# Hand-off of the masked diagonal blocks to DRAM: which DMA queue carries the S and R halves, and the waits around it

A Trainium2 kernel in raw Bass, reviewed for correctness before it was run.

## The reference

~~~python
import numpy as np
import jax
import jax.numpy as jnp
def _softmax(x, axis=-1):
    return jax.nn.softmax(x, axis=axis)
def _gelu(x):
    return jax.nn.gelu(x, approximate=True)
def _silu(x):
    return jax.nn.silu(x)
def _sigmoid(x):
    return jax.nn.sigmoid(x)
def _layernorm(x, axis=-1, eps=1e-05):
    m = jnp.mean(x, axis=axis, keepdims=True)
    v = jnp.var(x, axis=axis, keepdims=True)
    return (x - m) / jnp.sqrt(v + eps)
def _scatter_add(tgt, idx, src, axis=0):
    return tgt.at[idx].add(src)
def _segment_sum(src, seg, n):
    return jax.ops.segment_sum(src, seg, n)
kernel_name = 'mk_prb_d1_jaxref_r8_8d8976'
def setup_inputs(seed: int=0):
    np.random.seed(seed)
    _w = jnp.asarray
    def _L0_attn_setup():
        import jax, jax.numpy as jnp
        import numpy as np
        B, T, DM, H, DH = (4, 256, 128, 16, 64)
        DI = H * DH
        CLIP = 1.0
        LN_EPS = 1e-05
        key = jax.random.key(seed)
        ks = jax.random.split(key, 9)
        def xav(k, shape):
            lim = float(np.sqrt(6.0 / (shape[0] + shape[1])))
            return jax.random.uniform(k, shape, jnp.float32, -lim, lim)
        def kai(k, shape):
            lim = float(1.0 / np.sqrt(shape[1]))
            return jax.random.uniform(k, shape, jnp.float32, -lim, lim)
        return {'x': jax.random.normal(ks[0], (B, T, DM), jnp.float32), 'Wq': xav(ks[1], (DI, DM)), 'Wk': xav(ks[2], (DI, DM)), 'Wv': xav(ks[3], (DI, DM)), 'Wa': kai(ks[4], (DI, DM)), 'ba': jnp.full((DI,), 3.0, jnp.float32), 'Wb': kai(ks[5], (H, DM)), 'bb': jnp.zeros((H,), jnp.float32), 'Wg': kai(ks[6], (H, DM)), 'bg': jnp.zeros((H,), jnp.float32), 'WaR': kai(ks[7], (DI, DM)), 'baR': jnp.full((DI,), 3.0, jnp.float32), 'Wo': xav(ks[8], (DM, DI)), 'ln_w': jnp.ones((DM,), jnp.float32), 'ln_b': jnp.zeros((DM,), jnp.float32)}
    _L0_attn_in = _L0_attn_setup()
    def _L0_ffn_setup():
        import jax, jax.numpy as jnp
        import numpy as np
        D_IN, D_HID = (128, 512)
        def _ternary(key, shape):
            return jax.random.randint(key, shape, -1, 2).astype(jnp.float32)
        def _tlin(x, w, s):
            return jnp.einsum('bsi,oi->bso', x, w) * s
        key = jax.random.key(seed)
        ks = jax.random.split(key, 12)
        inv = lambda fan: 1.0 / np.sqrt(fan).astype(np.float32)
        return {'x': jax.random.normal(ks[0], (4, 256, D_IN), dtype=jnp.float32), 'w1_w': _ternary(ks[1], (D_HID, D_IN)), 'w1_s': jax.random.uniform(ks[2], (D_HID,), dtype=jnp.float32) * inv(D_IN), 'w2_w': _ternary(ks[3], (D_HID, D_IN)), 'w2_s': jax.random.uniform(ks[4], (D_HID,), dtype=jnp.float32) * inv(D_IN), 'h1_w': _ternary(ks[5], (D_HID, D_HID)), 'h1_s': jax.random.uniform(ks[6], (D_HID,), dtype=jnp.float32) * inv(D_HID), 'h2_w': _ternary(ks[7], (D_HID, D_HID)), 'h2_s': jax.random.uniform(ks[8], (D_HID,), dtype=jnp.float32) * inv(D_HID), 'w3_w': _ternary(ks[9], (D_IN, D_HID)), 'w3_s': jax.random.uniform(ks[10], (D_IN,), dtype=jnp.float32) * inv(D_HID)}
    _L0_ffn_in = _L0_ffn_setup()
    _d = {'L0_attn_x': _L0_attn_in['x'], 'L0_attn_Wq': _L0_attn_in['Wq'], 'L0_attn_Wk': _L0_attn_in['Wk'], 'L0_attn_Wv': _L0_attn_in['Wv'], 'L0_attn_Wa': _L0_attn_in['Wa'], 'L0_attn_ba': _L0_attn_in['ba'], 'L0_attn_Wb': _L0_attn_in['Wb'], 'L0_attn_bb': _L0_attn_in['bb'], 'L0_attn_Wg': _L0_attn_in['Wg'], 'L0_attn_bg': _L0_attn_in['bg'], 'L0_attn_WaR': _L0_attn_in['WaR'], 'L0_attn_baR': _L0_attn_in['baR'], 'L0_attn_Wo': _L0_attn_in['Wo'], 'L0_attn_ln_w': _L0_attn_in['ln_w'], 'L0_attn_ln_b': _L0_attn_in['ln_b'], 'L0_ffn_w1_w': _L0_ffn_in['w1_w'], 'L0_ffn_w1_s': _L0_ffn_in['w1_s'], 'L0_ffn_w2_w': _L0_ffn_in['w2_w'], 'L0_ffn_w2_s': _L0_ffn_in['w2_s'], 'L0_ffn_h1_w': _L0_ffn_in['h1_w'], 'L0_ffn_h1_s': _L0_ffn_in['h1_s'], 'L0_ffn_h2_w': _L0_ffn_in['h2_w'], 'L0_ffn_h2_s': _L0_ffn_in['h2_s'], 'L0_ffn_w3_w': _L0_ffn_in['w3_w'], 'L0_ffn_w3_s': _L0_ffn_in['w3_s']}
    _x0 = _d['L0_attn_x']
    _d['L0_attn_x'] = jax.random.normal(jax.random.fold_in(jax.random.key(seed), 1), (16, 256, 128), dtype=_x0.dtype)
    del _x0
    return _d
def reference(L0_attn_x, L0_attn_Wq, L0_attn_Wk, L0_attn_Wv, L0_attn_Wa, L0_attn_ba, L0_attn_Wb, L0_attn_bb, L0_attn_Wg, L0_attn_bg, L0_attn_WaR, L0_attn_baR, L0_attn_Wo, L0_attn_ln_w, L0_attn_ln_b, L0_ffn_w1_w, L0_ffn_w1_s, L0_ffn_w2_w, L0_ffn_w2_s, L0_ffn_h1_w, L0_ffn_h1_s, L0_ffn_h2_w, L0_ffn_h2_s, L0_ffn_w3_w, L0_ffn_w3_s):
    def _L0_attn_ref(x, Wq, Wk, Wv, Wa, ba, Wb, bb, Wg, bg, WaR, baR, Wo, ln_w, ln_b):
        import jax, jax.numpy as jnp
        import numpy as np
        B, T, DM, H, DH = (4, 256, 128, 16, 64)
        DI = H * DH
        CLIP = 1.0
        LN_EPS = 1e-05
        Bs, Ts, _ = x.shape
        residual = x
        mu = jnp.mean(x, -1, keepdims=True)
        var = jnp.mean((x - mu) ** 2, -1, keepdims=True)
        xn = (x - mu) / jnp.sqrt(var + LN_EPS) * ln_w + ln_b
        q = (xn @ Wq.T).reshape(Bs, Ts, H, DH)
        k = (xn @ Wk.T).reshape(Bs, Ts, H, DH)
        v = (xn @ Wv.T).reshape(Bs, Ts, H, DH)
        alpha = jax.nn.sigmoid(xn @ Wa.T + ba).reshape(Bs, Ts, H, DH)
        aR = jax.nn.sigmoid(xn @ WaR.T + baR).reshape(Bs, Ts, H, DH)
        beta = jax.nn.sigmoid(xn @ Wb.T + bb)
        gamma = jax.nn.sigmoid(xn @ Wg.T + bg)
        tm = lambda a: jnp.moveaxis(a, 1, 0)
        xs = (tm(q), tm(k), tm(v), tm(alpha), tm(aR), tm(beta), tm(gamma))
        S0 = jnp.zeros((Bs, H, DH, DH), x.dtype)
        def step(carry, inp):
            S, R = carry
            q_t, k_t, v_t, a_t, aR_t, b_t, g_t = inp
            kn = k_t / jnp.maximum(jnp.linalg.norm(k_t, axis=-1, keepdims=True), 1e-12)
            pred = jnp.einsum('bhji,bhj->bhi', S, kn)
            r = jnp.clip(v_t - pred, -CLIP, CLIP)
            S = a_t[..., None] * S
            kp = jnp.einsum('bhd,bhde->bhe', kn, S)
            S = S + b_t[..., None, None] * kn[..., None] * (v_t - kp)[..., None, :]
            o = jnp.einsum('bhji,bhj->bhi', S, q_t)
            R = aR_t[..., None] * R
            kpR = jnp.einsum('bhd,bhde->bhe', kn, R)
            R = R + g_t[..., None, None] * kn[..., None] * (r - kpR)[..., None, :]
            o = o + jnp.einsum('bhji,bhj->bhi', R, q_t)
            return ((S, R), o)
        _, os = jax.lax.scan(step, (S0, S0), xs)
        out = jnp.moveaxis(os, 0, 1).reshape(Bs, Ts, DI) @ Wo.T
        return out + residual
    def _L0_ffn_ref(x, w1_w, w1_s, w2_w, w2_s, h1_w, h1_s, h2_w, h2_s, w3_w, w3_s):
        import jax, jax.numpy as jnp
        import numpy as np
        D_IN, D_HID = (128, 512)
        def _ternary(key, shape):
            return jax.random.randint(key, shape, -1, 2).astype(jnp.float32)
        def _tlin(x, w, s):
            return jnp.einsum('bsi,oi->bso', x, w) * s
        h = jax.nn.silu(_tlin(x, w1_w, w1_s)) * _tlin(x, w2_w, w2_s)
        h = jax.nn.gelu(_tlin(h, h1_w, h1_s), approximate=False)
        h = jax.nn.gelu(_tlin(h, h2_w, h2_s), approximate=False)
        return _tlin(h, w3_w, w3_s)
    x = L0_attn_x
    xn = _layernorm(x, axis=-1)
    x = x + _L0_attn_ref(xn, L0_attn_Wq, L0_attn_Wk, L0_attn_Wv, L0_attn_Wa, L0_attn_ba, L0_attn_Wb, L0_attn_bb, L0_attn_Wg, L0_attn_bg, L0_attn_WaR, L0_attn_baR, L0_attn_Wo, L0_attn_ln_w, L0_attn_ln_b) + _L0_ffn_ref(xn, L0_ffn_w1_w, L0_ffn_w1_s, L0_ffn_w2_w, L0_ffn_w2_s, L0_ffn_h1_w, L0_ffn_h1_s, L0_ffn_h2_w, L0_ffn_h2_s, L0_ffn_w3_w, L0_ffn_w3_s)
    return x
_drawn_inputs = setup_inputs
def setup_inputs(seed=0):
    import zlib
    import numpy as np
    out = dict(_drawn_inputs(seed))
    spreads = {'L0_attn_ba': (3.0, 0.2),
     'L0_attn_bb': (0.0, 0.1),
     'L0_attn_bg': (0.0, 0.1),
     'L0_attn_baR': (3.0, 0.2),
     'L0_attn_ln_w': (1.0, 0.2),
     'L0_attn_ln_b': (0.0, 0.1)}
    factors = {}
    for name, (base, spread) in spreads.items():
        noise = np.random.default_rng([zlib.crc32(name.encode()), seed]).standard_normal(out[name].shape)
        drawn = base * np.exp(spread * noise) if base else spread * noise
        out[name] = jnp.asarray(drawn.astype(out[name].dtype))
    for name, factor in factors.items():
        out[name] = (out[name] * factor).astype(out[name].dtype)
    return out
~~~

## The kernel before

This version failed with a semaphore race:

~~~text
SemaphoreRace: Activation (I-55844) increments semaphore 173:n_out from 8064 to 8080 and is not ordered after SP (I-1891)'s wait for it >= 8064, which can be met by SP (I-1886) (incremented it to 7952), SP (I-1887) (incremented it to 7968), SP (I-1888) (incremented it to 7984), SP (I-1889) (incremented it to 8000), Activation (I-55800) (incremented it to 8016), Activation (I-55801) (incremented it to 8032), Activation (I-55802) (incremented it to 8048), Activation (I-55803) (incremented it to 8064) and also by SP (I-1887) (incremented it to 7968), SP (I-1888) (incremented it to 7984), SP (I-1889) (incremented it to 8000), Activation (I-55800) (incremented it to 8016), Activation (I-55801) (incremented it to 8032), Activation (I-55802) (incremented it to 8048), Activation (I-55803) (incremented it to 8064) and this update: on hardware the wait may pass after either.
~~~

Parts that the change does not touch are left out, as marked.

~~~python
import math
from contextlib import ExitStack
import numpy as np
import concourse.bass as bass
from concourse import mybir
F32 = mybir.dt.float32
I32 = mybir.dt.int32
ALU = mybir.AluOpType
ACT = mybir.ActivationFunctionType
AX = mybir.AxisListType
P = 128
B, T, DM = 16, 256, 128
H, DH = 16, 64
DI = H * DH
HID = 512
NBLK = B * T // P
QD = H // 4
NQ = B * QD
LAST = NQ - 1
C = 64
NCH = T // C
SUB = 32
MID = SUB // 2 - 1
BASE = 16
NM = 2 * NCH * 2
RING = 4
EPS = 1e-5
NORM_MIN2 = 1e-24
NORM_SHIFT = 20
EXP_MAX = 180.0
FFN_TOK = 512
GROUPS = B * T // FFN_TOK
LANE_STEPS = 2 * (BASE - 1) + 1
OPS = 6
WCOLS = 5 * 256
KF_S, QF_S, KP_S, KF_R, QF_R = range(5)
M_ID, M_BD, M_TRI, M_Z0, M_Z1 = 0, 128, 256, 448, 480
NCONST = 512
SEMAPHORES = {
# ... lines 40 to 51 left out
    "x_zeroed": "x_dram holds zeros",
    "w_loaded": "projection weights", "wo_loaded": "rows of Wo", "beta_in": "beta and gamma of the quad on all partitions (2 DMAs)",
    "k_ps": "k in PSUM", "q_ps": "q in PSUM", "a_ps": "S's decay gate in PSUM", "n2_ps": "squared norms", "r_ps": "R's decay gate in PSUM",
    "v_ps": "v in PSUM, tokens on partitions", "k_sq": "squares of k", "q_sb": "q in SBUF", "ea_sb": "exp(-z) of S", "er_sb": "exp(-z) of R",
# ... lines 56 to 62 left out
    "kend": "k decayed to the chunk's end", "kT_ps": "turned in PSUM (2)", "kT_sb": "turned in SBUF (2)",
    "pr_ps": "products in PSUM (6 a quad)", "pr_sb": "masked in SBUF (6 a quad)",
    "n_out": "N's diagonal blocks in DRAM (8 DMAs a quad)", "n_in": "one block a lane (2 DMAs)",
    "lane_step": "GpSimd's steps of the substitution (LANE_STEPS a quad)",
    "x_out": "inverses of 16 in DRAM (2 DMAs)", "x_in": "on their blocks (4 DMAs)", "zt": "turned",
    "nx0": "N X in PSUM, level 0", "p0_sb": "negated in SBUF", "zd0": "times Z in PSUM", "z0": "Z's 32-blocks complete",
# ... lines 69 to 88 left out
def delta_rule_layer(nc, x, win, woT, wbg_in, bbg_in, nb_in, lnw, lnb,
                     w1T, w2T, h1T, h2T, w3T, s1, s2, sh1, sh2, s3, consts, out):
    ctx = ExitStack()
    with ctx:
        def sb(name, cols, dt=F32, rows=P):
            return ctx.enter_context(nc.sbuf_tensor(name, [rows, cols], dt))
        bank = [ctx.enter_context(nc.psum_tensor(f"bank{i}", [P, 512], F32)) for i in range(8)]
        s = {name: ctx.enter_context(nc.semaphore(name)) for name in SEMAPHORES}
# ... lines 97 to 109 left out
        with ExitStack() as pa:
            def sa(name, cols):
                return pa.enter_context(nc.sbuf_tensor(name, [P, cols], F32))
# ... lines 113 to 130 left out
        with ExitStack() as pb:
            def sbb(name, cols, rows=P):
                return pb.enter_context(nc.sbuf_tensor(name, [rows, cols], F32))
            def ring(name, n, cols):
                return [sbb(f"{name}{i}", cols) for i in range(n)]
            wt = sbb("wt", WCOLS)
            wo = ring("wo", 2, 2 * DM)
# ... lines 138 to 155 left out
            KQF = ring("KQF", RING, 5 * 2 * (T - C))
# ... lines 157 to 159 left out
            AS = ring("AS", 3, NCH * 2 * 3 * C)
            AR = ring("AR", 3, NCH * 2 * 2 * C)
# ... lines 162 to 165 left out
            XF = sbb("XF", NM * C)
# ... lines 167 to 179 left out
        n_dram = nc.dram_tensor("n_dram", (2, 4, NM, SUB, SUB), F32).ap()
        x_dram = nc.dram_tensor("x_dram", (2, 4, NM, SUB, SUB), F32).ap()
        beta_dram = nc.dram_tensor("beta_dram", (2 * H, B * T), F32).ap()
        acc_dram = nc.dram_tensor("acc_dram", (P, B * T), F32).ap()
        PA0, PA1, PR0, PR1, IV, SB, RB, OB = bank
        hd = [slice(h * DH, (h + 1) * DH) for h in range(2)]
        def kqf(n, kind, p, c):
            o = (kind * 2 + p) * (T - C) + (c - 1) * C
            return KQF[n % RING][:, o:o + C]
        def prod(n, y, c, p, kind):
            o = ((c * 2 + p) * (3 - y) + kind) * C
            return (AS, AR)[y][n % 3][:, o:o + C]
        def zf(n, y, c, p):
            m = y * 2 * NCH + c * 2 + p
            return Zf[n % 2][:, m * C:(m + 1) * C]
        def pc(t, p):
            return t[:, p * DH:(p + 1) * DH]
        def on(n):
            return 0 <= n <= LAST
        def need(eng, name, value):
            if value > 0:
                eng.wait_ge(s[name], value)
        @block.sync
        def _(sp):
            sp.dma_start(xa[:, :].rearrange("p (n m) -> p n m", n=NBLK), x.rearrange("(n p) m -> p n m", p=P)).then_inc(s["ld_x"], 16)
            sp.dma_start(cst[:, :], consts).then_inc(s["ld_const"], 16)
            sp.dma_start(lnp[:, 0:1], lnw).then_inc(s["ld_small"], 16)
            sp.dma_start(lnp[:, 1:2], lnb).then_inc(s["ld_small"], 16)
            sp.dma_start(wbg[:, :], wbg_in).then_inc(s["ld_small"], 16)
            sp.dma_start(bbg[0:2 * H, :], bbg_in).then_inc(s["ld_small"], 16)
            sp.dma_start(nba[:, :], nb_in).then_inc(s["ld_small"], 16)
            sp.dma_start(w1[:, :], w1T).then_inc(s["ld_ffn"], 16)
            sp.dma_start(w2[:, :], w2T).then_inc(s["ld_ffn"], 16)
            sp.dma_start(v3(hw1[:, :], 4), h1T.rearrange("(k p) n -> p k n", p=P)).then_inc(s["ld_ffn"], 16)
            sp.dma_start(v3(hw2[:, :], 4), h2T.rearrange("(k p) n -> p k n", p=P)).then_inc(s["ld_ffn"], 16)
            sp.dma_start(v3(w3[:, :], 4), w3T.rearrange("(k p) n -> p k n", p=P)).then_inc(s["ld_ffn"], 16)
            for i, w in enumerate((s1, s2, sh1, sh2)):
                sp.dma_start(sc[:, 4 * i:4 * i + 4], w).then_inc(s["ld_ffn"], 16)
            sp.dma_start(s3b[:, :], s3.partition_broadcast(P)).then_inc(s["ld_ffn"], 16)
            sp.wait_ge(s["bg_ready"], 8)
            sp.dma_start(beta_dram, btab[0:2 * H, :]).then_inc(s["bg_out"], 16)
            sp.wait_ge(s["ffn_added"], GROUPS + 1)
            sp.dma_start(acc_dram, acc[:, :]).then_inc(s["acc_out"], 16)
            sp.wait_ge(s["bg_out"], 16)
            sp.wait_ge(s["ready"], 2)
            sp.dma_start(x_dram.rearrange("r e m a b -> (r e m) (a b)"), XF[:, :]).then_inc(s["x_zeroed"], 16)
            def load_weights(n):
                need(sp, "v_ps", n)
                sp.dma_start(wt[:, :], win[(n % QD) * P:(n % QD + 1) * P, :]).then_inc(s["w_loaded"], 16)
            def load_beta(n):
                need(sp, "kb", n)
                for h in range(2):
                    src = beta_dram.rearrange("(g h r) t -> g h r t", g=QD, h=2)[n % QD, h][:, (n // QD) * T:(n // QD + 1) * T]
                    sp.dma_start(v3(beta[hd[h], :], 4), src.partition_broadcast(DH)).then_inc(s["beta_in"], 16)
            def load_wo(n):
                need(sp, "out_ps", n - 1)
                sp.dma_start(v3(wo[n % 2][:, :], 2), woT[(n % QD) * 2 * P:(n % QD + 1) * 2 * P, :].rearrange("(p r) m -> r p m", p=2)).then_inc(s["wo_loaded"], 16)
            def lanes_out(n):
                need(sp, "lane_step", (n + 1) * LANE_STEPS)
                need(sp, "x_in", (n - 1) * 4 * 16)
                if n == 0:
                    sp.wait_ge(s["x_zeroed"], 16)
                half_lanes = 4 * NM
                for j in range(2):
                    blk = slice(j * BASE, (j + 1) * BASE)
                    sp.dma_start(x_dram[n % 2].rearrange("e m a b -> (e m) a b")[:, blk, blk],
                                 v3(lane_x[j * half_lanes:(j + 1) * half_lanes, :], BASE)).then_inc(s["x_out"], 16)
                need(sp, "x_out", (n + 1) * 2 * 16)
                need(sp, "nx0", n)
                need(sp, "zt", n)
                for e in range(4):
                    i = e % 2
                    sp.dma_start(v3(XF[e * SUB:(e + 1) * SUB, :], NM)[:, :, i * SUB:(i + 1) * SUB],
                                 x_dram[n % 2, e].rearrange("m a b -> a m b")).then_inc(s["x_in"], 16)
            def blocks_out(n):
                need(sp, "pr_sb", OPS * n + NCH)
                need(sp, "n_in", (n - 1) * 2 * 16)
                for e in range(4):
                    quad, cols = slice(e * SUB, (e + 1) * SUB), slice(e % 2 * SUB, (e % 2 + 1) * SUB)
                    src = AS[n % 3][quad, :].rearrange("p (m k t) -> p m k t", m=2 * NCH, t=C)[:, :, 0, cols]
                    sp.dma_start(n_dram[n % 2, e, 0:2 * NCH].rearrange("m s t -> s m t"), src).then_inc(s["n_out"], 16)
            def lanes_in(n):
                need(sp, "n_out", (n + 1) * 8 * 16)
                need(sp, "lane_step", n * LANE_STEPS)
                half_lanes = 4 * NM
                for j in range(2):
                    blk = slice(j * BASE, (j + 1) * BASE)
                    sp.dma_start(v3(lane_n[j * half_lanes:(j + 1) * half_lanes, :], BASE),
                                 n_dram[n % 2].rearrange("e m s t -> (e m) s t")[:, blk, blk]).then_inc(s["n_in"], 16)
            def load_acc(b):
                need(sp, "acc_out", 16)
                need(sp, "stored", (b - 1) * 16)
                sp.dma_start(rows[b % 2][:, :], acc_dram[:, b * T:(b + 1) * T]).then_inc(s["acc_in"], 16)
            def store_acc(b):
                need(sp, "acc_add", QD * (b + 1))
                sp.dma_start(out[b * T:(b + 1) * T, :].rearrange("(n p) m -> p n m", p=P), v3(rows[b % 2][:, :], 2)).then_inc(s["stored"], 16)
            def body(k):
                if on(k + 1):
                    lanes_out(k + 1)
                if on(k):
                    load_wo(k)
                    if k % QD == 0:
                        load_acc(k // QD)
                if on(k + 2):
                    blocks_out(k + 2)
                    lanes_in(k + 2)
                if on(k + 4):
                    load_weights(k + 4)
                    load_beta(k + 4)
                if on(k - 1) and (k - 1) % QD == QD - 1:
                    store_acc((k - 1) // QD)
            load_weights(0)
            load_beta(0)
            for k in range(-3, LAST + 2):
                body(k)
            sp.wait_ge(s["stored"], B * 16)
        @block.tensor
        def _(pe):
            pe.wait_ge(s["ld_const"], 16)
            for norm, (src, sem, val) in enumerate(((xc, s["xn_ready"], 1), (sq, s["norm_done"], 1))):
                pe.wait_ge(sem, val)
                for gr in range(8):
                    if norm:
                        pe.wait_ge(s["xnT_sb"], gr + 1)
                    for j in range(4):
                        n = 4 * gr + j
                        ins = pe.transpose(bank[gr][:, j * P:(j + 1) * P], src[:, n * P:(n + 1) * P], ident)
                    ins.then_inc(s["xnT_ps"], 1)
            pe.wait_ge(s["xnT_sb"], 16)
            pe.wait_ge(s["ld_small"], 16 * 5)
            for n in range(8):
                pe.matmul(bank[n][0:2 * H, :], wbg[:, :], xhT[:, n * 512:(n + 1) * 512], start=True, stop=True).then_inc(s["bg_ps"], 1)
            pe.wait_ge(s["ld_ffn"], 16 * 10)
            pe.wait_ge(s["bg_ready"], 8)
            with pe.Fori(0, GROUPS) as gi:
                for o in range(4):
                    if o >= 2:
                        pe.wait_ge(s["h1_sb"], gi * 4 + (o - 1))
                    pe.matmul(bank[2 * (o % 2)][:, :], w1[:, o * P:(o + 1) * P], xnT[:, bass.ds(gi * FFN_TOK, FFN_TOK)], start=True, stop=True)
                    pe.matmul(bank[2 * (o % 2) + 1][:, :], w2[:, o * P:(o + 1) * P], xnT[:, bass.ds(gi * FFN_TOK, FFN_TOK)], start=True, stop=True).then_inc(s["up_ps"], 1)
                for o in range(4):
                    if o == 0:
                        pe.wait_ge(s["ffn_added"], gi + 1)
                    if o >= 2:
                        pe.wait_ge(s["g1_sb"], gi * 4 + (o - 1))
                    for k in range(4):
                        if o == 0:
                            pe.wait_ge(s["h1_sb"], gi * 4 + k + 1)
                        ins = pe.matmul(bank[4 + o % 2][:, :], hw1[:, k * HID + o * P:k * HID + (o + 1) * P], hA[:, k * FFN_TOK:(k + 1) * FFN_TOK], start=(k == 0), stop=(k == 3))
                    ins.then_inc(s["g1_ps"], 1)
                for o in range(4):
                    if o >= 2:
                        pe.wait_ge(s["g2_sb"], gi * 4 + (o - 1))
                    for k in range(4):
                        if o == 0:
                            pe.wait_ge(s["g1_sb"], gi * 4 + k + 1)
                        ins = pe.matmul(bank[6 + o % 2][:, :], hw2[:, k * HID + o * P:k * HID + (o + 1) * P], hB[:, k * FFN_TOK:(k + 1) * FFN_TOK], start=(k == 0), stop=(k == 3))
                    ins.then_inc(s["g2_ps"], 1)
                for tb in range(4):
                    for k in range(4):
                        if tb == 0:
                            pe.wait_ge(s["g2_sb"], gi * 4 + k + 1)
                        ins = pe.matmul(bank[4][:, tb * P:(tb + 1) * P], hA[:, k * FFN_TOK + tb * P:k * FFN_TOK + (tb + 1) * P], w3[:, k * DM:(k + 1) * DM], start=(k == 0), stop=(k == 3))
                ins.then_inc(s["down_ps"], 1)
            pe.wait_ge(s["ready"], 2)
            def xh(n):
                return xhT[:, (n // QD) * T:(n // QD + 1) * T]
            def wcol(kind, p):
                return wt[:, kind * 256 + p * P:kind * 256 + (p + 1) * P]
            def project_kq(n):
                need(pe, "w_loaded", (n + 1) * 16)
                need(pe, "kT_sb", 2 * (n - 1))
                need(pe, "kn", n)
                need(pe, "vt_sb", n)
                for p in range(2):
# ... lines 355 to 373 left out
            def project_v(n):
                need(pe, "n2_cl", n + 1)
                for c in range(NCH):
                    for h in range(2):
                        ins = pe.matmul(PA1[hd[h], c * P:(c + 1) * P], xh(n)[:, c * C:(c + 1) * C], wt[:, 4 * 256 + h * P:4 * 256 + (h + 1) * P],
# ... lines 379 to 390 left out
            def products(n, g):
                y, chunks = (0, (g,)) if g < NCH else (1, (2 * (g - NCH), 2 * (g - NCH) + 1))
                kinds, kq_first = (3, 0) if y == 0 else (2, 3)
                dst = (PR0, PR1)[g % 2]
                need(pe, "kq", n + 1)
                need(pe, "kdiag", n + 1)
                need(pe, "kfar", n + 1)
                need(pe, "pr_sb", OPS * n + g - 1)
                for ci, c in enumerate(chunks):
                    for p in range(2):
                        m = (y * 2 + p) * NCH + c
                        o = (ci * 2 + p) * kinds * C
                        for i in range(2):
# ... lines 404 to 408 left out
            def level0_nx(n):
                need(pe, "x_in", (n + 1) * 4 * 16)
                need(pe, "pr_sb", OPS * (n + 1))
                need(pe, "z1", n)
                need(pe, "acc_add", n - 1)
                for y in range(2):
                    for c in range(NCH):
                        for p in range(2):
                            m = y * 2 * NCH + c * 2 + p
                            for e in range(4):
                                r = slice(e * SUB, (e + 1) * SUB)
                                ins = pe.matmul(IV[r, m * BASE:(m + 1) * BASE], prod(n, y, c, p, 0)[r, e % 2 * SUB:(e % 2 + 1) * SUB],
                                                XF[r, m * C + e % 2 * SUB:m * C + e % 2 * SUB + BASE], start=True, stop=True)
                ins.then_inc(s["nx0"], 1)
            def level0_zd(n):
                need(pe, "p0_sb", n + 1)
                need(pe, "zt", n + 1)
                for m in range(NM):
                    for e in range(4):
                        r = slice(e * SUB, (e + 1) * SUB)
                        o = m * C + e % 2 * SUB + BASE
                        ins = pe.matmul(IV[e * SUB:e * SUB + BASE, 256 + m * BASE:256 + (m + 1) * BASE], P0[r, m * BASE:(m + 1) * BASE],
                                        Zf[n % 2][r, o:o + BASE], start=True, stop=True)
                ins.then_inc(s["zd0"], 1)
            def level1_nx(n):
                need(pe, "xc", n + 1)
                for y in range(2):
                    for c in range(NCH):
                        for p in range(2):
                            m = y * 2 * NCH + c * 2 + p
                            for h in range(2):
                                r, t = slice(h * C, h * C + SUB), slice(h * C + SUB, (h + 1) * C)
                                ins = pe.matmul(IV[t, m * SUB:(m + 1) * SUB], prod(n, y, c, p, 0)[r, SUB:C], Xc[r, m * SUB:(m + 1) * SUB],
                                                start=True, stop=True)
                ins.then_inc(s["nx1"], 1)
            def level1_zd(n):
                need(pe, "p1_sb", n + 1)
                for m in range(NM):
                    for h in range(2):
                        r, t = slice(h * C, h * C + SUB), slice(h * C + SUB, (h + 1) * C)
                        ins = pe.matmul(IV[r, m * SUB:(m + 1) * SUB], P1[t, m * SUB:(m + 1) * SUB], Zf[n % 2][t, m * C + SUB:(m + 1) * C],
                                        start=True, stop=True)
# ... lines 451 to 640 left out
        def _(dve):
# ... lines 642 to 654 left out
            mean, var, std, rstd = (st[:, i * NBLK:(i + 1) * NBLK] for i in range(4))
            for i, (src, cen, dst) in enumerate(((xa, xc, xc), (xc, sq, sq))):
                link(dve.tensor_reduce(mean, n3(src), axis=AX.X, op=ALU.add))
                link(dve.tensor_scalar(mean, mean, 1.0 / DM, None, ALU.mult))
                dve.tensor_tensor(n3(cen), n3(src), bc(mean), ALU.subtract).then_inc(s["x_ready"], 1)
                dve.wait_ge(s["x_ready"], i + 1)
                dve.wait_ge(s["xc_sq"], i + 1)
# ... lines 662 to 686 left out
            dve.memset(rst[:, :], 1.0)
            for t in AS + AR:
                dve.memset(t[:, :], 0.0)
            dve.drain().then_inc(s["zeroed"], 1)
# ... lines 691 to 709 left out
            def running_sums(n, y):
                need(dve, ("ls_sb", "lr_sb")[y], n + 1)
                if y == 0:
                    need(dve, "e_full", n)
                    need(dve, "dfar", n)
                o = slice(y * 2 * T, (y + 1) * 2 * T)
                dve.tensor_tensor_scan(cum[:, o], rst[:, :], dk[:, o], 0.0, ALU.mult, ALU.add).then_inc(s["cum"], 1)
            def from_anchors(n):
# ... lines 718 to 728 left out
            def own_half(n):
                need(dve, "e_k", n + 1)
                need(dve, "kb", n + 1)
                need(dve, "pr_ps", OPS * n)
                need(dve, "kend", n)
                dve.tensor_tensor(v4(Kt[:, :], NM, 3)[:, :, 0:3:2, :], v4(ek[:, 0:4 * T], NM, 2), v4(kb[:, :], NM, 2), ALU.mult).then_inc(s["kdiag"], 1)
            def operands_k(n):
                need(dve, "e_rel", n + 1)
                need(dve, "kn", n + 1)
                need(dve, "pr_ps", OPS * n)
                dve.tensor_tensor(v3(kq[:, :], 5)[:, 0:4:3, :], v3(erel[:, :], 2), both(kn), ALU.mult).then_inc(s["kk"], 1)
            def operands_q(n):
# ... lines 741 to 746 left out
            def mask_products(n, g):
                need(dve, "pr_ps", OPS * n + g + 1)
                src = (PR0, PR1)[g % 2]
                if g < NCH:
                    dst, kinds, reps = AS[n % 3][:, g * 6 * C:(g + 1) * 6 * C], 3, 2
                else:
                    dst, kinds, reps = AR[n % 3][:, (g - NCH) * 8 * C:(g - NCH + 1) * 8 * C], 2, 4
                mask = cst[:, M_TRI:M_TRI + kinds * C].bitcast(I32).unsqueeze(1).to_broadcast([P, reps, kinds * C])
                dve.copy_predicated(v3(dst, reps), mask, v3(src[:, 0:reps * kinds * C], reps)).then_inc(s["pr_sb"], 1)
            def turn_inverse(n):
                need(dve, "x_in", (n + 1) * 4 * 16)
                need(dve, "ry_ps", 4 * (n - 1))
                dve.transpose(Zf[n % 2][:, :], XF[:, :]).then_inc(s["zt"], 1)
            def level0(n):
                need(dve, "zd0", n + 1)
                need(dve, "zt", n + 1)
                mask = v3(cst[:, M_Z0:M_Z0 + SUB].bitcast(I32), 2).unsqueeze(1).to_broadcast([P, NM, 2, BASE])
                src = v3(IV[:, 256:512], NM).unsqueeze(2).to_broadcast([P, NM, 2, BASE])
                zv = Zf[n % 2][:, :].rearrange("p (m i e t) -> p m i e t", m=NM, i=2, e=2)[:, :, :, 1, :]
                dve.copy_predicated(zv, mask, src).then_inc(s["z0"], 1)
            def turn_level0(n):
                need(dve, "z0", n + 1)
# ... lines 769 to 777 left out
            def s_state(n, c):
# ... lines 779 to 781 left out
                else:
                    need(dve, "ss_sb", 3 * n + c)
                    need(dve, "e_full", n + 1)
                    for p in range(2):
                        ins = dve.scalar_tensor_tensor(out=pc(Sst[(c + 1) % 2], p), in0=pc(Sst[c % 2], p), scalar=dec[n % RING][:, p * NCH + c:p * NCH + c + 1],
                                                       in1=SB[:, 2 * P + p * DH:2 * P + (p + 1) * DH], op0=ALU.mult, op1=ALU.add)
                    ins.then_inc(s["ss_sb"], 1)
# ... lines 789 to 797 left out
            def r_state(n, c):
# ... lines 799 to 801 left out
                else:
                    need(dve, "rs_sb", 3 * n + c)
                    for p in range(2):
                        o = (2 + p) * NCH + c
                        ins = dve.scalar_tensor_tensor(out=pc(Rst[(c + 1) % 2], p), in0=pc(Rst[c % 2], p), scalar=dec[n % RING][:, o:o + 1],
                                                       in1=RB[:, 2 * P + p * DH:2 * P + (p + 1) * DH], op0=ALU.mult, op1=ALU.add)
# ... lines 808 to 892 left out
        def _(pool):
# ... lines 894 to 917 left out
            def far_half(n):
                need(pool, "e_k", n + 1)
                need(pool, "kb", n + 1)
                need(pool, "pr_ps", OPS * n)
                need(pool, "kend", n)
                pool.tensor_tensor(v3(Kt[:, :], NM)[:, :, SUB:2 * SUB], v3(ek[:, 4 * T:6 * T], NM), v3(kb[:, :], NM)[:, :, 0:SUB], ALU.mult).then_inc(s["kfar"], 1)
            def to_end(n):
                need(pool, "kdiag", n + 1)
                need(pool, "kfar", n + 1)
                need(pool, "kT_ps", 2 * n)
                pool.tensor_tensor(v4(kend[:, :], 4, 3), v4(Kt[:, :], 4, NCH)[:, :, 0:3, SUB:],
                                   v3(ek[:, 6 * T:], 4)[:, :, 0:3].unsqueeze(3).to_broadcast([P, 4, 3, C]), ALU.mult).then_inc(s["kend"], 1)
            def small_inverses(n):
                L = P
                done = n * LANE_STEPS
                need(pool, "x_out", n * 2 * 16)
                pool.tensor_copy(lane_x[:, :], lane_id[:, :]).then_inc(s["lane_step"], 1)
                need(pool, "n_in", (n + 1) * 2 * 16)
                xv = v3(lane_x[:, :], BASE)
                for m in range(BASE - 1):
# ... lines 938 to 964 left out
        def _(act):
            def stats(i, src, dst):
                act.wait_ge(s["x_ready"], i + 1)
                act.activation(dst[:, :], src[:, :], ACT.Square).then_inc(s["xc_sq"], 1)
                act.wait_ge(s["stat_ready"], i + 1)
                act.activation(st[:, 2 * NBLK:3 * NBLK], st[:, NBLK:2 * NBLK], ACT.Sqrt, bias=small[:, 2:3]).then_inc(s["rstd_sq"], 1)
# ... lines 971 to 982 left out
                act.activation(btab[0:2 * H, n * 512:(n + 1) * 512], bank[n][0:2 * H, :], ACT.Sigmoid, bias=bbg[0:2 * H, :]).then_inc(s["bg_ready"], 1)
            act.wait_ge(s["ld_ffn"], 16 * 10)
            with act.Fori(0, GROUPS) as gi:
                for o in range(4):
                    act.wait_ge(s["up_ps"], gi * 4 + o + 1)
                    act.activation(silu[:, o * FFN_TOK:(o + 1) * FFN_TOK], bank[2 * (o % 2)][:, :], ACT.Silu, scale=sc[:, o:o + 1]).then_inc(s["silu_sb"], 1)
                for o in range(4):
                    act.wait_ge(s["g1_ps"], gi * 4 + o + 1)
                    act.activation(hB[:, o * FFN_TOK:(o + 1) * FFN_TOK], bank[4 + o % 2][:, :], ACT.Gelu, scale=sc[:, 8 + o:9 + o]).then_inc(s["g1_sb"], 1)
                for o in range(4):
                    act.wait_ge(s["g2_ps"], gi * 4 + o + 1)
                    act.activation(hA[:, o * FFN_TOK:(o + 1) * FFN_TOK], bank[6 + o % 2][:, :], ACT.Gelu, scale=sc[:, 12 + o:13 + o]).then_inc(s["g2_sb"], 1)
            act.wait_ge(s["ready"], 2)
            act.wait_ge(s["nba"], 1)
            def squares(n):
                need(act, "k_ps", n + 1)
                act.activation(ksq[:, :], PA0[:, :], ACT.Square).then_inc(s["k_sq"], 1)
            def copy_q(n):
                need(act, "q_ps", n + 1)
                need(act, "kq", n)
                need(act, "kfull", n)
                act.activation(q[:, :], PA1[:, :], ACT.Copy).then_inc(s["q_sb"], 1)
            def gate(n, y):
                need(act, ("a_ps", "r_ps")[y], n + 1)
                if y == 0:
                    need(act, "kq", n)
                    need(act, "kfull", n)
                for p in range(2):
                    col = (n % QD) * 4 + y * 2 + p
                    ins = act.activation(ea[:, (y * 2 + p) * T:(y * 2 + p + 1) * T], PA1[:, p * T:(p + 1) * T], ACT.Exp, scale=-1.0, bias=nba[:, col:col + 1])
                ins.then_inc(s[("ea_sb", "er_sb")[y]], 1)
            def log_decay(n, y):
                need(act, ("cl_s", "cl_r")[y], n + 1)
                o = slice(y * 2 * T, (y + 1) * 2 * T)
                act.activation(dk[:, o], ea[:, o], ACT.Ln, bias=small[:, 0:1]).then_inc(s[("ls_sb", "lr_sb")[y]], 1)
            def norms(n):
                need(act, "n2_cl", n + 1)
                act.activation(n2[:, :], n2[:, :], ACT.Ln, scale=float(2 ** NORM_SHIFT)).then_inc(s["rn_ln"], 1)
                need(act, "rn_ln", n + 1)
                act.activation(n2[:, :], n2[:, :], ACT.Exp, scale=-0.5, bias=small[:, 1:2]).then_inc(s["rn_sb"], 1)
            def copy_v(n):
                need(act, "v_ps", n + 1)
                need(act, "sr_sub", 4 * (n - RING + 1))
                act.activation(vt[n % RING][:, :], PA1[:, :], ACT.Copy).then_inc(s["vt_sb"], 1)
            def from_begin(n):
                need(act, "cum", 2 * n + 2)
                need(act, "kfull", n)
                need(act, "rs_sb", 3 * (n - RING + 1))
                act.activation(dec[n % RING][:, :], v3(cum[:, :], NM)[:, :, C - 1], ACT.Exp, scale=-1.0)
                act.activation(v3(efull[:, :], 4), v3(cum[:, :], 4)[:, :, C:], ACT.Exp, scale=-1.0).then_inc(s["e_full"], 1)
            def from_anchor(n):
                need(act, "dm", n + 1)
                need(act, "kq", n)
                act.activation(erel[:, :], dk[:, 0:4 * T], ACT.Exp, scale=-1.0).then_inc(s["e_rel"], 1)
            def to_anchor(n):
                need(act, "dfar", n + 1)
                need(act, "kdiag", n)
                need(act, "kend", n)
                act.activation(ek[:, :], dk[:, :], ACT.Exp).then_inc(s["e_k"], 1)
            def copy_kend(n):
                need(act, "rs_ps", 3 * (n - RING + 1))
                for y in range(2):
                    need(act, "kT_ps", 2 * n + y + 1)
                    act.activation(kendT[n % RING][:, y * 2 * (T - C):(y + 1) * 2 * (T - C)], (PA0, PA1)[y][:, 0:2 * (T - C)], ACT.Copy).then_inc(s["kT_sb"], 1)
            def level0(n):
                need(act, "nx0", n + 1)
                act.activation(P0[:, :], IV[:, 0:NM * BASE], ACT.Copy, scale=-1.0).then_inc(s["p0_sb"], 1)
            def level1(n):
                need(act, "nx1", n + 1)
                act.activation(P1[:, :], IV[:, :], ACT.Copy, scale=-1.0).then_inc(s["p1_sb"], 1)
            def blocks_out(n):
                need(act, "pr_sb", OPS * (n + 1))
                need(act, "n_in", (n - 1) * 2 * 16)
                for e in range(4):
                    quad, cols = slice(e * SUB, (e + 1) * SUB), slice(e % 2 * SUB, (e % 2 + 1) * SUB)
                    src = AR[n % 3][quad, :].rearrange("p (m k t) -> p m k t", m=2 * NCH, t=C)[:, :, 0, cols]
                    act.dma_start(n_dram[n % 2, e, 2 * NCH:4 * NCH].rearrange("m s t -> s m t"), src).then_inc(s["n_out"], 16)
            def s_solved(n, c):
                need(act, "sy_ps", 4 * n + c + 1)
                act.activation(yS[c % 2][:, :], SB[:, P:2 * P], ACT.Copy).then_inc(s["sy_sb"], 1)
            def r_solved(n, c):
                need(act, "ry_ps", 4 * n + c + 1)
                act.activation(yR[c % 2][:, :], RB[:, P:2 * P], ACT.Copy).then_inc(s["ry_sb"], 1)
            def copy_out(n):
                need(act, "o_ps", n + 1)
                need(act, "out_ps", n)
                act.activation(oS[:, :].rearrange("p (r c t) -> p c r t", r=2, c=NCH), v4(OB[:, :], NCH, 2), ACT.Copy).then_inc(s["o_sb"], 1)
            def body(k):
                a, b, l, d, e = on(k + 3), on(k + 2), on(k + 1), on(k), on(k - 1)
                if a:
                    squares(k + 3)
                if e:
                    copy_out(k - 1)
                if a:
                    copy_q(k + 3)
                if d:
                    s_solved(k, 0)
                if a:
                    gate(k + 3, 0)
                    gate(k + 3, 1)
                if d:
                    r_solved(k, 0)
                if a:
                    log_decay(k + 3, 0)
                    log_decay(k + 3, 1)
                if d:
                    s_solved(k, 1)
                if a:
                    norms(k + 3)
                    from_begin(k + 3)
                if d:
                    r_solved(k, 1)
                if b:
                    blocks_out(k + 2)
                if a:
                    from_anchor(k + 3)
                if d:
                    s_solved(k, 2)
                if a:
                    to_anchor(k + 3)
                    copy_v(k + 3)
                if l:
                    level0(k + 1)
                if d:
                    r_solved(k, 2)
                if b:
                    copy_kend(k + 2)
                if d:
                    s_solved(k, 3)
                if l:
                    level1(k + 1)
                if d:
                    r_solved(k, 3)
            for k in range(-3, LAST + 2):
                body(k)
def kernel(**inputs):
    import concourse.bacc as _bacc
    from concourse import mybir as _mybir
    from concourse.bass_utils import run_bass_kernel_spmd as _run
    a = {k.removeprefix("L0_"): np.asarray(w) for k, w in inputs.items()}
    arrays = {
        "x": a["attn_x"].reshape(B * T, DM),
        "win": np.concatenate(
            [a[f"attn_{w}"].reshape(QD, 4 * DH, DM).transpose(0, 2, 1) for w in ("Wq", "Wk", "Wa", "WaR")]
            + [a["attn_Wv"].reshape(QD, 2, 2, DH, DM).transpose(0, 4, 2, 1, 3).reshape(QD, DM, 4 * DH)], axis=2).reshape(QD * DM, WCOLS),
        "woT": a["attn_Wo"].T,
        "wbg": np.stack([a["attn_Wb"], a["attn_Wg"]]).reshape(2, QD, 2, 2, DM).transpose(4, 1, 3, 0, 2).reshape(DM, 2 * H),
        "bbg": np.stack([a["attn_bb"], a["attn_bg"]]).reshape(2, QD, 2, 2).transpose(1, 3, 0, 2).reshape(2 * H, 1),
        "nb": np.stack([a["attn_ba"].reshape(QD, 2, P), a["attn_baR"].reshape(QD, 2, P)], axis=1).transpose(3, 0, 1, 2).reshape(P, 4 * QD),
        "lnw": a["attn_ln_w"].reshape(DM, 1), "lnb": a["attn_ln_b"].reshape(DM, 1),
        "w1T": a["ffn_w1_w"].T, "w2T": a["ffn_w2_w"].T, "h1T": a["ffn_h1_w"].T, "h2T": a["ffn_h2_w"].T,
        "w3T": a["ffn_w3_w"].T,
        **{n: a[k].reshape(HID // P, P).T for n, k in (("s1", "ffn_w1_s"), ("s2", "ffn_w2_s"), ("sh1", "ffn_h1_s"), ("sh2", "ffn_h2_s"))},
        "s3": a["ffn_w3_s"],
        "consts": constant_tiles().reshape(P, NCONST),
    }
    nc = _bacc.Bacc("TRN2", target_bir_lowering=False, num_devices=1)
    feed, args = {}, []
    for name, w in arrays.items():
        w = np.ascontiguousarray(w)
        feed[f"in_{name}"] = w
        args.append(nc.dram_tensor(f"in_{name}", w.shape, _mybir.dt.from_np(w.dtype), kind="ExternalInput").ap())
    out = nc.dram_tensor("out_y", (B * T, DM), F32, kind="ExternalOutput").ap()
    delta_rule_layer(nc, *args, out)
    r = _run(nc, [feed], core_ids=[0])
    return r.results[0]["out_y"].reshape(B, T, DM)
~~~

## The change

For each quad, the 32x32 diagonal blocks of N for S and R go from the masked products in AS and AR to `n_dram`, and `lanes_in` reads back their 16x16 diagonal blocks, one a lane. The change issues all eight DMAs of a quad from the SP queue: the S half after four masked products, the R half after all six. The `n_out` count that `lanes_in` waits for then has one issuing engine. ScalarE loses the four DMAs and their two waits.

~~~diff
--- before.py
+++ after.py
@@ -250,15 +250,16 @@
                 for e in range(4):
                     i = e % 2
                     sp.dma_start(v3(XF[e * SUB:(e + 1) * SUB, :], NM)[:, :, i * SUB:(i + 1) * SUB],
                                  x_dram[n % 2, e].rearrange("m a b -> a m b")).then_inc(s["x_in"], 16)
-            def blocks_out(n):
-                need(sp, "pr_sb", OPS * n + NCH)
-                need(sp, "n_in", (n - 1) * 2 * 16)
+            def blocks_out(n, y):
+                need(sp, "pr_sb", OPS * n + (NCH, OPS)[y])
+                if y == 0:
+                    need(sp, "n_in", (n - 1) * 2 * 16)
                 for e in range(4):
                     quad, cols = slice(e * SUB, (e + 1) * SUB), slice(e % 2 * SUB, (e % 2 + 1) * SUB)
-                    src = AS[n % 3][quad, :].rearrange("p (m k t) -> p m k t", m=2 * NCH, t=C)[:, :, 0, cols]
-                    sp.dma_start(n_dram[n % 2, e, 0:2 * NCH].rearrange("m s t -> s m t"), src).then_inc(s["n_out"], 16)
+                    src = (AS, AR)[y][n % 3][quad, :].rearrange("p (m k t) -> p m k t", m=2 * NCH, t=C)[:, :, 0, cols]
+                    sp.dma_start(n_dram[n % 2, e, y * 2 * NCH:(y + 1) * 2 * NCH].rearrange("m s t -> s m t"), src).then_inc(s["n_out"], 16)
             def lanes_in(n):
                 need(sp, "n_out", (n + 1) * 8 * 16)
                 need(sp, "lane_step", n * LANE_STEPS)
                 half_lanes = 4 * NM
@@ -280,9 +281,10 @@
                     load_wo(k)
                     if k % QD == 0:
                         load_acc(k // QD)
                 if on(k + 2):
-                    blocks_out(k + 2)
+                    blocks_out(k + 2, 0)
+                    blocks_out(k + 2, 1)
                     lanes_in(k + 2)
                 if on(k + 4):
                     load_weights(k + 4)
                     load_beta(k + 4)
@@ -1049,15 +1051,8 @@
                 act.activation(P0[:, :], IV[:, 0:NM * BASE], ACT.Copy, scale=-1.0).then_inc(s["p0_sb"], 1)
             def level1(n):
                 need(act, "nx1", n + 1)
                 act.activation(P1[:, :], IV[:, :], ACT.Copy, scale=-1.0).then_inc(s["p1_sb"], 1)
-            def blocks_out(n):
-                need(act, "pr_sb", OPS * (n + 1))
-                need(act, "n_in", (n - 1) * 2 * 16)
-                for e in range(4):
-                    quad, cols = slice(e * SUB, (e + 1) * SUB), slice(e % 2 * SUB, (e % 2 + 1) * SUB)
-                    src = AR[n % 3][quad, :].rearrange("p (m k t) -> p m k t", m=2 * NCH, t=C)[:, :, 0, cols]
-                    act.dma_start(n_dram[n % 2, e, 2 * NCH:4 * NCH].rearrange("m s t -> s m t"), src).then_inc(s["n_out"], 16)
             def s_solved(n, c):
                 need(act, "sy_ps", 4 * n + c + 1)
                 act.activation(yS[c % 2][:, :], SB[:, P:2 * P], ACT.Copy).then_inc(s["sy_sb"], 1)
             def r_solved(n, c):
@@ -1091,10 +1086,8 @@
                     norms(k + 3)
                     from_begin(k + 3)
                 if d:
                     r_solved(k, 1)
-                if b:
-                    blocks_out(k + 2)
                 if a:
                     from_anchor(k + 3)
                 if d:
                     s_solved(k, 2)
~~~

## The check

The check is the build for the chip, then a run in the instruction-level simulator with its race detector on. The run must end, and the outputs must be finite and agree with the reference within bounds. The ways it can end:

A. it passes
B. a data race: two accesses to the same memory (SBUF, PSUM or DRAM) that nothing orders, a PSUM bank conflict among them
C. a semaphore race: a wait that different increments can meet, or an increment or clear that is not ordered with a wait and can change what the wait sees
D. deadlock or hang: instructions wait on each other for ever, whether the build finds the cycle, the simulator stops, or the run times out
E. NaN or inf turns up in an output or on the way
F. wrong values: finite, but they differ from the reference by more than the check allows
G. a read of memory that was never written or still holds another tile's data, or an access out of bounds
H. the build refuses the kernel: no space, an operand or instruction that the hardware rules do not allow, or a check of the builder such as low-precision accumulation
I. the chip stops the program with an error

## The review, before the run

**`n_out`, the semaphore that failed.** Before, four of the eight DMAs came from ScalarE. Quad 63's first increment (8064 to 8080) was not ordered after SP's wait for 8064 in `lanes_in(62)`. In earlier trips an order probably came by way of `load_weights`, PE's projection and ScalarE's `squares(k + 3)`. That chain ends when `k + 3` passes LAST.

Now `body` runs `blocks_out(k + 2, 0)`, `blocks_out(k + 2, 1)`, `lanes_in(k + 2)` on one engine. By the wait for `(n + 1) * 8 * 16`, exactly 8(n+1) DMAs have been issued, so every one must land. Quad n+1's increments follow the wait in program order. The last total is 64 * 128 = 8192. Closed.

**`pr_sb`.** VectorE makes six increments a quad, g = 0..3 for AS and 4..5 for AR. `OPS * n + (NCH, OPS)[y]` gives 6n+4 and 6n+6, so each half is masked before its DMA reads it.

**`n_dram`.** Slot n%2 was last read by `lanes_in(n-2)`. The y = 0 call waits for `n_in` at (n-1)*32 and y = 1 follows it on SP. The halves 0:8 and 8:16 are disjoint and fill NM = 16.

**`n_in`.** `lanes_in(n)` waits for `n * LANE_STEPS`, after GpSimd's wait for n*32. SP's own older wait is then already met by ordered increments.

**AR reuse.** `mask_products(n+3)` overwrites AR[n%3]. The chain `n_out`, `n_in`, `lane_step`, `x_out`, `x_in`, `level0_nx(n)` should put the DMA read before `products(n+3)`. AS already relied on it. PE's body order is not shown.

**Deadlock.** SP's new wait for 6(n+1) was already implied: `lanes_in` needed the R DMAs, which needed that count. ScalarE only waits less. `b` is still used by `copy_kend`.

**Order that ScalarE lost.** Its later writes carry their own waits: `erel` on `kq`, `ek` on `kdiag` and `kend`, `vt` on `sr_sub`, `kendT` on `rs_ps`, `P0` and `P1` on `nx0` and `nx1`, `dec` on `rs_sb`. None visibly leans on `pr_sb` or `n_in`.

**Order that SP lost.** Through `n_out`, SP used to learn ScalarE's progress. Its DMAs touch no buffer that ScalarE writes in this loop. Weights, beta, XF and lane tiles are guarded by `v_ps`, `kb`, `nx0` with `zt`, and `lane_step`.

**Other DMA counts.** `x_in` is 4 a quad, and the next four wait for both readers. `x_out` is 2 and `lane_step` guards the next pair. `w_loaded` and `beta_in` have one load in flight. `stored` ends at 256 after 16 stores.

**Least trusted: `wo_loaded`.** `load_wo(n)` waits for `out_ps` at n-1 only, so the load for n may be in flight while PE still has to wait for n*16 for the output of n-1. The Trainium skill's DMA page says two DMAs in flight on one semaphore can meet a wait with a mixture of completions.

Most trips ran clean, so either `lane_step` carries an order there or the detector accepts this pattern. In the last trips the k+3 work is gone. At k = 63 there is no `lanes_out`, so `load_wo(63)` follows only `out_ps` 62, while PE's wait for 63*16 = 1008 comes later. The PE and GpSimd bodies are not shown, so this cannot be closed. The old run stopped with SP's quad-63 block DMAs not yet counted, so these last loads were probably never judged.

**Shapes, build, numerics.** The R access pattern and destination equal the removed ScalarE ones, with no new tile or dtype. Values are unchanged in kind, but the old run ended before any comparison.

The reported race is closed by program order and no visible dependency is broken. The remaining doubt is the drain of the pipeline.

A 0.50, B 0.06, C 0.30, D 0.02, E 0.02, F 0.06, G 0.02, H 0.01, I 0.01

Forecast: A.

## The result

The version failed with a semaphore race.

~~~text
SemaphoreRace: PE (I-38449) waits for semaphore $133 wo_loaded >= 1008, which can be met by SP (I-2251) (incremented it to 1008) and also by SP (I-2253) (incremented it to 1024): on hardware the wait may pass after either.
~~~

## The repair

A later version passed the same check. Against the failing version:

~~~diff
--- before.py
+++ after.py
@@ -227,18 +227,19 @@
                 need(sp, "v_ps", n)
                 sp.dma_start(wt[:, :], win[(n % QD) * P:(n % QD + 1) * P, :]).then_inc(s["w_loaded"], 16)
             def load_beta(n):
                 need(sp, "kb", n)
                 for h in range(2):
                     src = beta_dram.rearrange("(g h r) t -> g h r t", g=QD, h=2)[n % QD, h][:, (n // QD) * T:(n // QD + 1) * T]
                     sp.dma_start(v3(beta[hd[h], :], 4), src.partition_broadcast(DH)).then_inc(s["beta_in"], 16)
             def load_wo(n):
                 need(sp, "out_ps", n - 1)
+                need(sp, "wo_loaded", n * 16)
                 sp.dma_start(v3(wo[n % 2][:, :], 2), woT[(n % QD) * 2 * P:(n % QD + 1) * 2 * P, :].rearrange("(p r) m -> r p m", p=2)).then_inc(s["wo_loaded"], 16)
             def lanes_out(n):
                 need(sp, "lane_step", (n + 1) * LANE_STEPS)
                 need(sp, "x_in", (n - 1) * 4 * 16)
                 if n == 0:
                     sp.wait_ge(s["x_zeroed"], 16)
                 half_lanes = 4 * NM
                 for j in range(2):
                     blk = slice(j * BASE, (j + 1) * BASE)
~~~

## Why

**The lines.** `load_wo(n)` waits only for `out_ps` at n - 1, then issues one DMA that adds 16 to `wo_loaded`. The `out_ps` wait protects the buffer: `wo[n % 2]` was last used by quad n - 2. Nothing in `load_wo` makes load n wait until load n - 1 has landed, although both raise the same semaphore.

**The arithmetic.** `wo_loaded` is raised nowhere else in the code shown, by 16 a load. The value 1008 is 63 * 16, so the first increment in the message belongs to `load_wo(62)`. The value 1024 is 64 * 16, which is `load_wo(63)`. With QD = 4 and LAST = 63, the SP body gives this order:

- k = 62: `lanes_out(63)`, then `load_wo(62)`. `load_acc` is skipped because 62 % 4 is 2. Quads 64 and 66 do not exist, and 61 % 4 is 1, so there is no store.
- k = 63: no `lanes_out`, since quad 64 does not exist. `load_wo(63)` waits for `out_ps` >= 62 and issues its DMA.

One instruction, the `out_ps` wait, stands between the two DMAs, which agrees with I-2251 and I-2253. That wait concerns the outputs of quads 0 to 61. By the loads' numbering, PE's wait for 1008 is the one for the Wo rows of quad 62. Nothing on SP orders load 63 behind that wait or behind the completion of load 62. Increments of both loads can therefore supply the count of 1008, which is what the message says.

**Why only at the end.** Load 63, at k = 63, is the only one of the 64 loads without a `lanes_out` ahead of it in the same body. In trips up to 62, `lanes_out(k + 1)` stands first and waits on `lane_step`, `x_in`, `x_out`, `nx0` and `zt`. The waits of `blocks_out` and `lanes_in`, which follow each load up to 61, are also missing between loads 62 and 63. No earlier `wo_loaded` wait was reported, so some order through these waits probably covered them. The visible `nx0` link reaches `level0_nx(k)` and from there `acc_add` at k - 1, which covers only quads up to k - 2, one quad short. The path that sufficed is not settled.

**Relation to the change.** The diff does not touch `load_wo`. The previous run stopped at the `n_out` race, so the fault was very likely already there and hidden by it. That the old version had it is not run. The `n_out` race did not return in this run, and the later version passed with the new hand-off in place.

**The repair.** The only added line is `need(sp, "wo_loaded", n * 16)` before the DMA. For n = 63 SP waits for 1008 before it issues the load that leads to 1024. At that point only loads 0 to 62 have been issued, so 1008 can be reached only when all of them have landed. PE's wait may still pass late, after 1024, but it can no longer pass before load 62 is complete. The two loads use different buffers, so a late pass does no harm.

This is a cure, because the mixture of completions is excluded. The new wait depends only on SP's own earlier DMAs, so it cannot close a cycle, and for n = 0 `need` emits nothing. The `out_ps` wait stays necessary for buffer reuse and does not help with the race. The diff holds no other line, and the version with it passed.

## On a chip

It could do harm on a chip: with loads 62 and 63 in flight together, some DMA engines can have counted for both while another has not yet finished load 62, so PE could read rows of `wo[0]` left from load 60 and the output would then be wrong. This rests on the Trainium skill's DMA page, which says a semaphore shared by two DMAs in flight can let a wait pass early and reports stale data seen on trn2; for this kernel it is not run.

## The review in hindsight

The review named the cause and chose another letter. Under "Least trusted" it gave the semaphore, the trip and the value: "`load_wo(63)` follows only `out_ps` 62, while PE's wait for 63*16 = 1008 comes later." It then gave A 0.50 and C 0.30.

The step that was given too much weight is "either `lane_step` carries an order there or the detector accepts this pattern". The second branch had the printed `n_out` message against it, where the detector rejected a wait that earlier increments alone, or a later one with most of them, could meet; there the increments came from two queues, so the message did not settle the case of one queue. On the first branch, the review itself had found that `lanes_out`, which holds one `lane_step` wait, is missing at k = 63; `lanes_in`, which holds the other, is missing from k = 62 on.

The omitted bodies left room for another order. Still, the SP code shows only one wait between the two DMAs, and it concerns quads up to 61. Clean earlier trips were no evidence for the one load that lacks their waits, and the old run had probably not judged it, as the review said.

The review was right that the `n_out` race was closed by program order on SP.

## What to carry to other kernels

For each DMA semaphore, ask whether load n + 1 can be issued before load n has landed; with two or more buffers, a buffer-reuse wait on the consumer does not by itself answer that. If it can, and a wait counts load n without load n + 1, wait on the semaphore's own previous total before issuing, or use one semaphore for each load in flight, and keep the buffer-reuse wait. Walk the last trips of a software pipeline separately, because waits belonging to the work on later items disappear there and an order they happened to give goes with them. After one race is repaired, check the code that the stopped run never reached.
